# A change to a kernel

A Trainium2 kernel in Tile for eight cores. Each change is traced through the code before it is run; then its result is given, and at the end why.

## The inputs

From the reference program:

~~~python
kernel_name = 'mk_decoder_preln_d1_seqx_r4_21a4c3'
~~~

The reference program's inputs, by name, type and shape, before any split over the cores:

~~~text
x: bfloat16 [16, 256, 512]
ctx_2048: bfloat16 [16, 256, 512]
L0_attn_Wqkv: bfloat16 [1536, 512]
L0_attn_bqkv: bfloat16 [1536]
L0_attn_Wo: bfloat16 [512, 512]
L0_attn_bo: bfloat16 [512]
L0_xattn_ssm_kernel: bfloat16 [32, 512]
L0_xattn_D: bfloat16 [32]
L0_ffn_gate_w: bfloat16 [8, 512]
L0_ffn_w1: bfloat16 [8, 512, 2048]
L0_ffn_b1: bfloat16 [8, 2048]
L0_ffn_w2: bfloat16 [8, 2048, 512]
L0_ffn_b2: bfloat16 [8, 512]
~~~

## The kernel

This version passes the check below. Lines that stand in the diff are not repeated here, as marked.

~~~python
import numpy as np
import ml_dtypes
import concourse.bass as bass
import concourse.tile as tile
from concourse import mybir
BF = mybir.dt.bfloat16
F32 = mybir.dt.float32
U32 = mybir.dt.uint32
ALU = mybir.AluOpType
ACTF = mybir.ActivationFunctionType
AX = mybir.AxisListType
GROUPS = [list(range(8))]
EPS = 1e-5
def input_shard_spec():
    ax = ("core_a", "core_b", "hbm")
    return {"x": (ax, None, None), "ctx_2048": (ax, None, None)}
def _consts():
    ident = np.eye(128, dtype=np.float32)
    q = np.arange(128)[:, None]
    k = np.arange(128)[None, :]
    mask = np.where(k > q, -1e30, 0.0).astype(np.float32)
    rot = np.zeros((128, 128), np.float32)
    for h in range(4):
        for d in range(16):
            rot[h * 32 + d + 16, h * 32 + d] = -1.0
            rot[h * 32 + d, h * 32 + d + 16] = 1.0
    p = np.arange(16, dtype=np.float32)
    theta = np.power(np.float32(10000.0), -(np.float32(2.0) ** p) / np.float32(32)).astype(np.float32)
    pos = np.arange(1, 257, dtype=np.float32)[:, None]
    c = pos * theta
    ang = np.concatenate([c, c], axis=-1)
    cos = np.tile(np.cos(ang).T, (4, 1)).astype(np.float32)
    sin = np.tile(np.sin(ang).T, (4, 1)).astype(np.float32)
    return np.concatenate([ident, mask, rot, cos, sin], axis=1).astype(ml_dtypes.bfloat16)
def _ap(view, dims, extra=0):
    return bass.AP(view.tensor, view.offset + extra, [list(view.ap[0])] + [list(d) for d in dims])
def kernel(tc, ins, outs):
    nc = tc.nc
    x, ctx = ins["x"], ins["ctx_2048"]
    wqkv, bqkv, wo, bo = ins["L0_attn_Wqkv"], ins["L0_attn_bqkv"], ins["L0_attn_Wo"], ins["L0_attn_bo"]
    ssm, dvec = ins["L0_xattn_ssm_kernel"], ins["L0_xattn_D"]
    gate_w, w1, b1, w2, b2 = (ins["L0_ffn_" + n] for n in ("gate_w", "w1", "b1", "w2", "b2"))
    out = outs[0]
    cdram = nc.inline_tensor(_consts(), name="consts_tab")
    iota_dram = nc.inline_tensor(np.tile(np.arange(8, dtype=np.float32), (128, 1)), name="iota_tab")
    pe, dve, act, pool = nc.tensor, nc.vector, nc.scalar, nc.gpsimd
    keep = tc.alloc_tile_pool(name="keep", bufs=1)
    dram = tc.alloc_tile_pool(name="dram", bufs=1, space=bass.MemoryType.DRAM)
    early = tc.alloc_tile_pool(name="early", bufs=1)
    ps_sc = tc.alloc_tile_pool(name="ps_sc", bufs=1, space=bass.MemoryType.PSUM)
    ps_g = tc.alloc_tile_pool(name="ps_g", bufs=4, space=bass.MemoryType.PSUM)
    order = tc.manual_schedule()
    order.__enter__()
    ones = keep.tile([128, 128], BF, name="ones")
    ones_m = keep.tile([128, 128], BF, name="ones_m")
    ones_f = keep.tile([128, 128], F32, name="ones_f")
    epst = keep.tile([128, 1], F32, name="epst")
    xn3 = keep.tile([128, 4, 512], BF, name="xn3")
    warm = xn3[:, 0, :]
    pool.memset(warm, 0.5)
    pool.memset(epst[:], EPS)
    cst = keep.tile([128, 896], BF, name="cst")
    x_sb = keep.tile([128, 4, 512], BF, name="x_sb")
    c_sb = early.tile([128, 4, 512], BF, name="c_sb")
    w_sb = [early.tile([128, 4, 512], BF, name="w_sb", bufs=3) for i in range(3)]
    kp = early.tile([32, 640], BF, name="kp")
    d_sb = early.tile([32, 1], BF, name="d_sb")
# ... lines 68 to 74 stand in the diff
    xr = x.rearrange("b (u p) d -> p (b u) d", p=128)
    wr = lambda i: wqkv[512 * i : 512 * i + 512, :].rearrange("(r p) c -> p r c", p=128)
    nc.sync.dma_start(out=x_sb[:, 0:2, :], in_=xr[:, 0:2, :])
    nc.scalar.dma_start(out=cst[:, 0:384], in_=cdram[:, 0:384])
# ... lines 79 to 87 stand in the diff
    pool.memset(kp[:, 0:128], 0.0)
    pool.tensor_tensor(out=kp[:, 128:129], in0=kp[:, 128:129], in1=d_sb[:], op=ALU.add)
    pool.dma_start(out=pad[:], in_=kp[:])
    pool.memset(ones[:], 1.0)
    pool.memset(ones_m[:], 1.0 / 512)
    pool.memset(ones_f[:], 1.0)
# ... lines 94 to 100 stand in the diff
    for i in range(4):
        src = bass.AP(pad.tensor if hasattr(pad, "tensor") else pad, i * 8 * 640 + 1, [[1, 128], [640, 8], [1, 512]])
        nc.sync.dma_start(out=G[:, 8 * i : 8 * i + 8, :], in_=src)
        if i == 2:
            wo_sb = early.tile([128, 4, 512], BF, name="w_sb", bufs=3)
            nc.sync.dma_start(out=wo_sb[:], in_=wo.rearrange("(r p) c -> p r c", p=128))
    ident = cst[:, 0:128]
    maskd = cst[:, 128:256]
    rot = cst[:, 256:384]
    cos = _ap(cst[:, 384:640], [[0, 2], [1, 256]])
    sin = _ap(cst[:, 640:896], [[0, 2], [1, 256]])
    def heat(n):
        ps = ps_g.tile([128, 512], F32, name="g")
        for _ in range(n):
            pe.matmul(ps[:], warm[:, 0:128], warm, start=True, stop=True)
    def evac(eng, o, i):
        if eng == "A":
            act.copy(o, i)
        elif eng == "P":
            pool.tensor_copy(o, i)
        else:
            dve.tensor_copy(o, i)
    xnT = early.tile([128, 4, 512], BF, name="xnT")
    mv = early.tile([128, 4, 2], F32, name="mv")
    rs = early.tile([128, 4], F32, name="rs")
    xns = [early.tile([128, 512], BF, name=f"xn{t}") for t in range(4)]
    WT = early.tile([128, 4, 1536], BF, name="WT")
    WoT = early.tile([128, 4, 512], BF, name="WoT")
    def ln1_stats(hh):
        for tt in (2 * hh, 2 * hh + 1):
            st = early.tile([128, 6], F32, name="st", bufs=2)
            dve.bn_stats(st[:], x_sb[:, tt, :])
            dve.bn_aggr(mv[:, tt, :], st[:])
        rsl = rs[:, 2 * hh : 2 * hh + 2]
        act.activation(rsl, mv[:, 2 * hh : 2 * hh + 2, 1], ACTF.Ln, bias=epst[:])
        act.activation(rsl, rsl, ACTF.Exp, scale=-0.5)
    def ln1_apply(tt):
        dve.tensor_scalar(xns[tt][:], x_sb[:, tt, :], mv[:, tt, 0:1], rs[:, tt : tt + 1], ALU.subtract, ALU.mult)
    def trans4(src, dst, eng):
        tp = ps_g.tile([128, 4, 128], BF, name="g")
        for ct in range(4):
            pe.transpose(tp[:, ct, :], src(ct), ident)
        evac(eng, dst, tp[:])
    def xtrans(tt, eng):
        trans4(lambda ct: xns[tt][:, ct * 128 : ct * 128 + 128], xnT[:, :, tt * 128 : tt * 128 + 128], eng)
    def wtrans(j, eng):
        trans4(lambda ct: w_sb[j // 4][:, j % 4, ct * 128 : ct * 128 + 128], WT[:, :, j * 128 : j * 128 + 128], eng)
    def wotrans(r, eng):
        trans4(lambda ct: wo_sb[:, r, ct * 128 : ct * 128 + 128], WoT[:, :, r * 128 : r * 128 + 128], eng)
    qkT = [None] * 8
    v3 = lambda t: t[:].rearrange("p (b s) -> p b s", b=2)
    rope = {}
    def proj1(j):
        ps = ps_g.tile([128, 512], F32, name="g")
        for ct in range(4):
            pe.matmul(ps[:], WT[:, ct, j * 128 : j * 128 + 128], xnT[:, ct, :], start=ct == 0, stop=ct == 3)
        qs = early.tile([128, 512], BF, name="qs", bufs=2)
        act.activation(qs[:], ps[:], ACTF.Identity, bias=bq_sb[:, j : j + 1])
        qc = early.tile([128, 512], BF, name="qc", bufs=3)
        pool.tensor_tensor(out=v3(qc), in0=v3(qs), in1=cos, op=ALU.mult)
        qn = early.tile([128, 512], BF, name="qn", bufs=3)
        dve.tensor_tensor(out=v3(qn), in0=v3(qs), in1=sin, op=ALU.mult)
        rope[j] = (qc, qn)
    def proj2(j):
        qc, qn = rope[j]
        ps2 = ps_g.tile([128, 512], F32, name="g")
        pe.matmul(ps2[:], rot, qn[:], start=True, stop=True)
        qt = early.tile([128, 512], BF, name=f"qk{j}")
        dve.tensor_tensor(out=qt[:], in0=ps2[:], in1=qc[:], op=ALU.add)
        qkT[j] = qt
    V = early.tile([128, 4, 512], BF, name="V")
    def vproj(tt, eng):
        ps = ps_g.tile([128, 512], F32, name="g")
        for ct in range(4):
            pe.matmul(ps[:], xnT[:, ct, tt * 128 : tt * 128 + 128], WT[:, ct, 1024:1536], start=ct == 0, stop=ct == 3)
        evac(eng, V[:, tt, :], ps[:])
    ctxT = early.tile([128, 4, 12, 64], BF, name="ctxT")
    crs = [None] * 4
    def crev(tt):
        crs[tt] = early.tile([128, 4, 128], BF, name="cr", bufs=2)
        dve.tensor_copy(crs[tt][:], _ap(c_sb[:, tt, 127:128], [[128, 4], [-1, 128]]))
    def ctrans(tt, eng):
        b, hh = tt // 2, tt % 2
        tp = ps_g.tile([128, 4, 128], BF, name="g")
        for ct in range(4):
            pe.transpose(tp[:, ct, :], crs[tt][:, ct, :], ident)
        o = _ap(ctxT[:, 0, 0, b * 32 + hh * 16 : b * 32 + hh * 16 + 1], [[768, 4], [1, 16], [64, 8]])
        evac(eng, o, tp[:].rearrange("p m (h i) -> p m h i", i=8))
    kv = [None] * 4
    def ctail():
        dve.tensor_copy(ctxT[:, :, 8:12, :], ctxT[:, :, 0:4, :])
    def pairs(mt, eng):
        t = early.tile([128, 5, 512], BF, name=f"kv{mt}")
# ... lines 194 to 200 stand in the diff
            h = 4 * h4 + hi
            for a in range(lt + 1):
                pe.matmul(
                    ps[:, hi, :, :],
                    G[:, h, (lt - a) * 128 : (lt - a) * 128 + 128],
                    _ap(kv[a][:, 0, h : h + 1], [[64, 40], [32, 2]]),
# ... lines 207 to 225 stand in the diff
        tp = ps_g.tile([128, 4, 8], BF, name="g")
        for ct in range(4):
            pe.transpose(tp[:, ct, :], gw_sb[:, ct * 128 : ct * 128 + 128], ident[0:8, 0:8])
        dve.tensor_copy(gwT[:], tp[:])
        tp = ps_g.tile([128, 128], BF, name="g")
        pe.transpose(tp[:], b1_sb[:], ident)
# ... lines 232 to 246 stand in the diff
        nm = negm[r % 3]
        for u in range(2):
            lo, hi = (0, 128) if u == 0 else (128, 384)
# ... lines 250 to 255 stand in the diff
            pe.transpose(tp[:, u, :], negm[r % 3][:, u, :], ident)
# ... lines 257 to 280 stand in the diff
        for kt in range(2):
            for num in range(2):
                for g in range(4):
                    p = PT[g // 2]
                    rhs = p[:, g % 2, 0:256] if kt == 0 else p[:, g % 2, 256:384]
                    c = 256 * num + (0 if kt == 0 else 128)
                    h0 = (4 * j + g) * 32
                    lhsT = V[:, 2 * b + kt, h0 : h0 + 32] if num == 0 else ones[:, 0:32]
                    pe.matmul(
                        yp[32 * g : 32 * g + 32, c : c + (256 if kt == 0 else 128)],
                        lhsT,
                        rhs,
                        start=(kt == 0 and num == 0),
                        stop=(kt == 1 and num == 1),
                        tile_position=(0, 32 * g),
                    )
        rec = early.tile([128, 256], F32, name="rec", bufs=2)
        act.activation(rec[:], yp[:, 256:512], ACTF.Ln)
# ... lines 299 to 464 stand in the diff
    part = keep.tile([128, 8], F32, name="part")
    dve.tensor_copy(part[:], ps[:])
    allp = keep.tile([128, 8, 8], F32, name="allp")
    with tc.collective(replica_groups=GROUPS, shared_outs=[allp[:]], sems=1) as cc:
        (recv,) = cc.sems
        inc = cc.remote_dma_broadcast_einops(allp[:], part[:], remote_sem=recv, repeat="R p f -> S p R f")
        cc.wait_inc(recv, inc, acquire=[allp[:]])
    tot = keep.tile([128, 8], F32, name="tot")
    dve.tensor_reduce(out=tot[:], in_=allp[:].rearrange("p r e -> p e r"), axis=AX.X, op=ALU.add)
    mx = keep.tile([128, 8], F32, name="mx")
    ix = keep.tile([128, 8], U32, name="ix")
    dve.max(out=mx[:], in_=tot[:])
    dve.max_index(out=ix[:], in_max=mx[:], in_values=tot[:])
    early.release()
    ffn = tc.alloc_tile_pool(name="ffn", bufs=1, reuse_waits="tile")
    W1 = [ffn.tile([128, 4, 2048], BF, name=f"W1_{e}") for e in range(2)]
    W2 = [ffn.tile([128, 16, 512], BF, name=f"W2_{e}") for e in range(2)]
    hT = [ffn.tile([128, 16, 512], BF, name=f"hT{e}") for e in range(2)]
    b2s = ffn.tile([128, 2, 512], BF, name="b2s")
# ... lines 484 to 491 stand in the diff
            nc.sync.dma_start(out=W2[k][:, 4 * c : 4 * c + 4, :], in_=src[:, 4 * c : 4 * c + 4, :])
    for k in range(2):
        nc.sync.dma_start(out=b2s[:, k, :], in_=b2[bass.ds(es[k], 1), :].to_broadcast([128, 512]))
    ixf = keep.tile([128, 8], F32, name="ixf")
    dve.tensor_copy(ixf[:], ix[:])
    lsel = []
    b1s = []
    for k in range(2):
        oh = keep.tile([128, 8], F32, name=f"oh{k}")
        dve.tensor_scalar(oh[:], iota[:], ixf[:, k : k + 1], None, ALU.is_equal)
        t = keep.tile([128, 16, 8], F32, name=f"b1m{k}")
        dve.tensor_tensor(out=t[:], in0=b1T[:].rearrange("p e f -> p f e"), in1=_ap(oh[:], [[0, 16], [1, 8]]), op=ALU.mult)
        bs = keep.tile([128, 16], F32, name=f"b1s{k}")
        dve.tensor_reduce(out=bs[:], in_=t[:], axis=AX.X, op=ALU.add)
        b1s.append(bs)
        t2 = keep.tile([128, 4, 8], F32, name=f"lgm{k}")
        dve.tensor_tensor(out=t2[:], in0=lg[:], in1=_ap(oh[:], [[0, 4], [1, 8]]), op=ALU.mult)
        ls_ = keep.tile([128, 4], F32, name=f"ls{k}")
        dve.tensor_reduce(out=ls_[:], in_=t2[:], axis=AX.X, op=ALU.add)
        lsel.append(ls_)
    ld = keep.tile([128, 4], F32, name="ld")
    dve.tensor_tensor(out=ld[:], in0=lsel[0][:], in1=lsel[1][:], op=ALU.subtract)
    th = keep.tile([128, 4], F32, name="th")
    act.activation(th[:], ld[:], ACTF.Tanh, scale=0.5)
    rw = keep.tile([128, 2, 4], F32, name="rw")
    dve.tensor_scalar(rw[:, 0, :], th[:], 0.5, 0.5, ALU.mult, ALU.add)
    dve.tensor_scalar(rw[:, 1, :], th[:], -0.5, 0.5, ALU.mult, ALU.add)
    for e in range(2):
        for ft in range(16):
            ps = ps_g.tile([128, 512], F32, name="g")
            for kt in range(4):
                pe.matmul(ps[:], W1[e][:, kt, ft * 128 : ft * 128 + 128], xn3[:, kt, :], start=kt == 0, stop=kt == 3)
            act.activation(hT[e][:, ft, :], ps[:], ACTF.Gelu_apprx_tanh, bias=b1s[e][:, ft : ft + 1])
    res = []
    for tt in range(4):
        b, u = tt // 2, tt % 2
        tp = ps_g.tile([128, 4, 128], BF, name="g")
        for lt in range(4):
            pe.transpose(tp[:, lt, :], x1T[b][:, lt, u * 128 : u * 128 + 128], ident)
        r = ffn.tile([128, 512], F32, name="res", bufs=2)
        r2 = ffn.tile([128, 512], F32, name=f"resb{tt}")
        dve.scalar_tensor_tensor(
            out=r[:], in0=b2s[:, 0, :], scalar=rw[:, 0, tt : tt + 1], in1=tp[:].rearrange("p a b -> p (a b)"), op0=ALU.mult, op1=ALU.add
        )
        dve.scalar_tensor_tensor(
# ... lines 537 to 562 stand in the diff
    ps_sc.release()
    dram.release()
    keep.release()
~~~

## The check

Each version is built for the chip and then run in the instruction-level simulator with its race detector on. The run must end, and the outputs must be finite and agree with the reference within bounds. A version can fail by a data race, a semaphore race, a deadlock, NaN or inf, wrong values, a read of memory that it has not written, or a refusal by the build. The simulator fills memory that was never written with NaN and refuses most reads of bytes that still belong to an earlier tile. Tile gives a tile its slot at its first write; tiles of one tag take their slots in the order in which the code first writes them, while other ready work may be reordered; a deadlock over slots is found when the kernel is built.

## Change 1, to the kernel above

~~~diff
--- before.py
+++ after.py
@@ -68,7 +68,8 @@
     pad = dram.tile([32, 640], BF, name="pad")
     G = early.tile([128, 32, 512], BF, name="G")
     bq_sb = keep.tile([128, 12], F32, name="bq_sb")
-    bo_sb = keep.tile([128, 4], F32, name="bo_sb")
+    bo_sb = early.tile([1, 512], BF, name="bo_sb")
+    bop = keep.tile([128, 512], BF, name="bop")
     b1_sb = early.tile([128, 128], BF, name="b1_sb")
     gw_sb = early.tile([8, 512], BF, name="gw_sb")
     iota = keep.tile([128, 8], F32, name="iota")
@@ -79,9 +80,10 @@
     nc.sync.dma_start(out=x_sb[:, 2:4, :], in_=xr[:, 2:4, :])
     nc.scalar.dma_start(out=w_sb[0][:], in_=wr(0))
     nc.sync.dma_start(out=w_sb[1][:], in_=wr(1))
+    nc.sync.dma_start(out=c_sb[:], in_=ctx.rearrange("b (u p) d -> p (b u) d", p=128))
     nc.scalar.dma_start(out=cst[:, 384:896], in_=cdram[:, 384:896])
     nc.sync.dma_start(out=w_sb[2][:], in_=wr(2))
-    nc.sync.dma_start(out=c_sb[:], in_=ctx.rearrange("b (u p) d -> p (b u) d", p=128))
+    act.preload_act_table_set("natural_log_exp_and_others")
     pool.dma_start(out=kp[:, 128:640], in_=ssm[:, :])
     pool.dma_start(out=d_sb[:], in_=dvec[:].unsqueeze(1))
     pool.dma_start(out=bq_sb[:], in_=bqkv.rearrange("(r p) -> p r", p=128), allow_slow_non_contiguous=True)
@@ -94,7 +96,8 @@
     negm = [early.tile([128, 2, 128], BF, name=f"negm{r}") for r in range(3)]
     for r in range(3):
         pool.memset(negm[r][:], 0.0)
-    pool.dma_start(out=bo_sb[:], in_=bo.rearrange("(r p) -> p r", p=128), allow_slow_non_contiguous=True)
+    pool.memset(bop[:], 0.0)
+    pool.dma_start(out=bo_sb[:], in_=bo[:].unsqueeze(0))
     pool.dma_start(out=b1_sb[:], in_=b1.rearrange("e (f p) -> (e f) p", p=128))
     pool.dma_start(out=gw_sb[:], in_=gate_w[:, :])
     pool.dma_start(out=iota[:], in_=iota_dram[:])
@@ -194,7 +197,7 @@
         base = ctxT[:, mt, 0, 0:1]
         eng.tensor_tensor(out=t[:], in0=_ap(base, [[0, 5], [1, 512]]), in1=_ap(base, [[64, 5], [1, 512]]), op=ALU.mult)
         kv[mt] = t
-    Y = [keep.tile([128, 2, 40, 32], BF, name=f"Y{lt}") for lt in range(4)]
+    Y = keep.tile([128, 4, 2, 2, 640], BF, name="Y")
     def conv(lt, h4, eng):
         ps = ps_g.tile([128, 4, 40, 2], F32, name="g")
         for hi in range(4):
@@ -207,19 +210,15 @@
                     start=a == 0,
                     stop=a == lt,
                 )
-        o = _ap(Y[lt][:, 0, 0, 4 * h4 : 4 * h4 + 1], [[1, 4], [32, 40], [1280, 2]])
+        o = _ap(Y[:, lt, 0, h4 // 4, 4 * (h4 % 4) : 4 * (h4 % 4) + 1], [[1, 4], [16, 40], [1280, 2]])
         evac(eng, o, ps[:])
-    bop = keep.tile([128, 4], F32, name="bop")
     def bo_prep():
         bv_bf = early.tile([128, 4], BF, name="bv_bf")
         dve.tensor_copy(bv_bf[:], bq_sb[:, 8:12])
-        tpb = ps_g.tile([128, 4], F32, name="g")
-        for lt in range(4):
-            for j in range(4):
-                pe.matmul(
-                    tpb[:, lt : lt + 1], WoT[:, j, lt * 128 : lt * 128 + 128], bv_bf[:, j : j + 1], start=j == 0, stop=j == 3
-                )
-        dve.tensor_tensor(out=bop[:], in0=tpb[:], in1=bo_sb[:], op=ALU.add)
+        tpb = ps_g.tile([128, 512], F32, name="g")
+        for j in range(4):
+            pe.matmul(tpb[0:1, :], bv_bf[:, j : j + 1], WoT[:, j, :], start=j == 0, stop=j == 3)
+        dve.tensor_tensor(out=bop[0:1, :], in0=tpb[0:1, :], in1=bo_sb[:], op=ALU.add)
     gwT = keep.tile([128, 4, 8], BF, name="gwT")
     b1T = keep.tile([128, 8, 16], F32, name="b1T")
     def gate_prep():
@@ -232,15 +231,21 @@
         dve.tensor_copy(b1T[:].rearrange("p e f -> p (e f)"), tp[:])
     yT = [early.tile([128, 4, 256], BF, name=f"yT{b}") for b in range(2)]
     rounds = [(b, j) for b in range(2) for j in range(4)]
-    def s_half(r, hf):
+    def qk(r):
         b, j = rounds[r]
-        qT, kT, t0 = qkT[j], qkT[4 + j], b * 256
+        return qkT[j], qkT[4 + j], b * 256
+    def hrows(hf):
+        return [slice(64 * hf + 32 * gi, 64 * hf + 32 * gi + 32) for gi in range(2)]
+    def s_mm(r, hf):
+        qT, kT, t0 = qk(r)
         sc = ps_sc.tile([128, 2, 512], F32, name="s1")
-        rows = [slice(32 * (2 * hf + gi), 32 * (2 * hf + gi) + 32) for gi in range(2)]
-        for gi, pr in enumerate(rows):
-            pe.matmul(sc[:, gi, 0:128], qT[pr, t0 : t0 + 128], kT[pr, t0 : t0 + 128], start=True, stop=False)
-        for gi, pr in enumerate(rows):
-            pe.matmul(sc[:, gi, 128:384], qT[pr, t0 + 128 : t0 + 256], kT[pr, t0 : t0 + 256], start=False, stop=False)
+        mm = []
+        for gi, pr in enumerate(hrows(hf)):
+            mm.append((sc[:, gi, 0:128], qT[pr, t0 : t0 + 128], kT[pr, t0 : t0 + 128], True, False))
+        for gi, pr in enumerate(hrows(hf)):
+            mm.append((sc[:, gi, 128:384], qT[pr, t0 + 128 : t0 + 256], kT[pr, t0 : t0 + 256], False, False))
+        return sc, mm
+    def s_post(r, hf, sc):
         for gi in range(2):
             o = _ap(sc[:, gi, 0:128], [[256, 2], [1, 128]])
             pe.matmul(o, ident, _ap(maskd, [[0, 2], [1, 128]]), start=False, stop=True)
@@ -250,6 +255,43 @@
             dve.tensor_reduce(
                 out=_ap(nm[:, u, 64 * hf : 64 * hf + 1], [[32, 2]]), in_=sc[:, :, lo:hi], axis=AX.X, op=ALU.max, negate=True
             )
+    def st_mm(r, hf):
+        qT, kT, t0 = qk(r)
+        s2 = ps_sc.tile([128, 2, 512], F32, name="s2")
+        mm = []
+        for gi, pr in enumerate(hrows(hf)):
+            mm.append((s2[:, gi, 0:256], kT[pr, t0 : t0 + 128], qT[pr, t0 : t0 + 256], True, False))
+        for gi, pr in enumerate(hrows(hf)):
+            mm.append((s2[:, gi, 256:384], kT[pr, t0 + 128 : t0 + 256], qT[pr, t0 + 128 : t0 + 256], False, False))
+        return s2, mm
+    def st_post(r, hf, s2, mT):
+        for gi, pr in enumerate(hrows(hf)):
+            pe.matmul(s2[:, gi, 0:256], ones[pr, :], mT[pr, :], start=False, stop=False)
+        for gi, pr in enumerate(hrows(hf)):
+            pe.matmul(s2[:, gi, 256:384], ones[pr, :], mT[pr, 128:256], start=False, stop=True)
+        pt = early.tile([128, 2, 384], BF, name="pt", bufs=4)
+        act.activation(pt[:], s2[:, :, 0:384], ACTF.Exp, scale=float(1.0 / np.sqrt(np.float32(32))))
+        dv = _ap(pt[:, 0, 0:1], [[384, 2], [256, 2], [1, 128]])
+        pool.affine_select(dv, dv, [[0, 2], [0, 2], [1, 128]], ALU.is_ge, 0.0, base=0, channel_multiplier=-1)
+        return pt
+    def emit(mm):
+        for o, l, rr, st, sp in mm:
+            pe.matmul(o, l, rr, start=st, stop=sp)
+    def s_half(r, hf):
+        sc, mm = s_mm(r, hf)
+        emit(mm)
+        s_post(r, hf, sc)
+    def s_st(r, hf, mT):
+        if r == 7:
+            s2, mm = st_mm(r, 1 - hf)
+            emit(mm)
+            return st_post(r, 1 - hf, s2, mT)
+        sc, ma = s_mm(r + 1, hf)
+        s2, mb = st_mm(r, 1 - hf)
+        emit(ma[:2] + mb[:2] + ma[2:] + mb[2:])
+        pt = st_post(r, 1 - hf, s2, mT)
+        s_post(r + 1, hf, sc)
+        return pt
     def m_transpose(r):
         tp = ps_g.tile([128, 2, 128], BF, name="g")
         for u in range(2):
@@ -257,24 +299,6 @@
         mT = early.tile([128, 256], BF, name="mT", bufs=2)
         dve.tensor_copy(mT[:], tp[:].rearrange("p a b -> p (a b)"))
         return mT
-    def st_half(r, hf, mT):
-        b, j = rounds[r]
-        qT, kT, t0 = qkT[j], qkT[4 + j], b * 256
-        s2 = ps_sc.tile([128, 2, 512], F32, name="s2")
-        rows = [slice(32 * (2 * hf + gi), 32 * (2 * hf + gi) + 32) for gi in range(2)]
-        for gi, pr in enumerate(rows):
-            pe.matmul(s2[:, gi, 0:256], kT[pr, t0 : t0 + 128], qT[pr, t0 : t0 + 256], start=True, stop=False)
-        for gi, pr in enumerate(rows):
-            pe.matmul(s2[:, gi, 256:384], kT[pr, t0 + 128 : t0 + 256], qT[pr, t0 + 128 : t0 + 256], start=False, stop=False)
-        for gi, pr in enumerate(rows):
-            pe.matmul(s2[:, gi, 0:256], ones[pr, :], mT[pr, :], start=False, stop=False)
-        for gi, pr in enumerate(rows):
-            pe.matmul(s2[:, gi, 256:384], ones[pr, :], mT[pr, 128:256], start=False, stop=True)
-        pt = early.tile([128, 2, 384], BF, name="pt", bufs=4)
-        act.activation(pt[:], s2[:, :, 0:384], ACTF.Exp, scale=float(1.0 / np.sqrt(np.float32(32))))
-        dv = _ap(pt[:, 0, 0:1], [[384, 2], [256, 2], [1, 128]])
-        pool.affine_select(dv, dv, [[0, 2], [0, 2], [1, 128]], ALU.is_ge, 0.0, base=0, channel_multiplier=-1)
-        return pt
     def av(r, PT):
         b, j = rounds[r]
         yp = ps_g.tile([128, 512], F32, name="g")
@@ -299,166 +323,213 @@
         act.activation(rec[:], rec[:], ACTF.Exp, scale=-1.0)
         dve.tensor_tensor(out=yT[b][:, j, :], in0=yp[:, 0:256], in1=rec[:], op=ALU.mult)
     x1T = [keep.tile([128, 4, 256], BF, name=f"x1T{b}") for b in range(2)]
-    x0s = [keep.tile([128, 4, 256], BF, name=f"x0T{b}") for b in range(2)]
-    sqs = [None] * 4
-    qxs = [keep.tile([128, 4, 384], BF, name=f"qx{b}") for b in range(2)]
-    stat = {}
-    def ln_a(k, src, sq):
-        st = ps_g.tile([128, 2, 256], F32, name="g")
+    C = {}
+    lg = keep.tile([128, 4, 8], F32, name="lg")
+    perm = lambda t: t.rearrange("p l (h i) -> p l i h", i=8)
+    def proj_a1(c):
+        b, u = c
+        ps = ps_g.tile([128, 4, 128], F32, name="g")
+        C[c] = {"ps": ps}
+        for lt in range(4):
+            ls = slice(lt * 128, lt * 128 + 128)
+            pe.matmul(ps[:, lt, :], x_sb[:, 2 * b + u, ls], ident, start=lt == 0, stop=False)
+            pe.matmul(ps[:, lt, :], bop[:, ls], ones[:], start=False, stop=False)
+            for j in range(3):
+                pe.matmul(ps[:, lt, :], WoT[:, j, ls], yT[b][:, j, 128 * u : 128 * u + 128], start=False, stop=False)
+    def proj_a2(c):
+        b, u = c
+        for lt in range(4):
+            ls = slice(lt * 128, lt * 128 + 128)
+            pe.matmul(C[c]["ps"][:, lt, :], WoT[:, 3, ls], yT[b][:, 3, 128 * u : 128 * u + 128], start=False, stop=lt == 3)
+    def proj_b(c):
+        d = C[c]
+        d["x0"] = keep.tile([128, 4, 128], BF, name="x0T", bufs=4)
+        d["sq"] = keep.tile([128, 4, 128], BF, name="sq", bufs=3)
+        act.copy(d["x0"][:].rearrange("p l (i h) -> p l i h", i=8), perm(d["ps"][:]))
+        if c[0] == 0:
+            act.activation(d["sq"][:], d["x0"][:], ACTF.Square)
+        else:
+            dve.tensor_tensor(out=d["sq"][:], in0=d["x0"][:], in1=d["x0"][:], op=ALU.mult)
+    def ln_a(c, src, sq):
+        st = ps_g.tile([128, 2, 128], F32, name="g")
         for lt in range(4):
             pe.matmul(st[:, 0, :], ones_m[:], src[:, lt, :], start=lt == 0, stop=False)
         for lt in range(4):
             pe.matmul(st[:, 1, :], ones_m[:], sq[:, lt, :], start=False, stop=lt == 3)
-        mb = keep.tile([128, 256], BF, name="mb", bufs=2)
-        m2 = keep.tile([128, 256], F32, name="m2", bufs=2)
-        rb = keep.tile([128, 256], BF, name="rb", bufs=2)
+        mb = keep.tile([128, 128], BF, name="mb", bufs=3)
+        m2 = keep.tile([128, 128], F32, name="m2", bufs=3)
+        rb = keep.tile([128, 128], BF, name="rb", bufs=3)
         act.activation(m2[:], st[:, 0, :], ACTF.Square)
         act.copy(mb[:], st[:, 0, :])
         dve.scalar_tensor_tensor(out=m2[:], in0=st[:, 1, :], scalar=EPS, in1=m2[:], op0=ALU.add, op1=ALU.subtract)
         act.activation(m2[:], m2[:], ACTF.Ln)
         act.activation(rb[:], m2[:], ACTF.Exp, scale=-0.5)
-        stat[k] = (mb, rb)
-    def ln_b(k, src, dst):
-        mb, rb = stat[k]
-        xc = keep.tile([128, 4, 256], BF, name="xc", bufs=1)
-        dve.tensor_tensor(out=xc[:], in0=src[:], in1=_ap(mb[:], [[0, 4], [1, 256]]), op=ALU.subtract)
-        dve.tensor_tensor(out=dst, in0=xc[:], in1=_ap(rb[:], [[0, 4], [1, 256]]), op=ALU.mult)
-    def proj(b, lt):
-        if lt == 0:
-            sqs[b] = keep.tile([128, 4, 256], BF, name="sq", bufs=2)
-        x0T, sq = x0s[b], sqs[b]
-        ls = slice(lt * 128, lt * 128 + 128)
-        ps = ps_g.tile([128, 256], F32, name="g")
-        for u in range(2):
-            pe.matmul(ps[:, u * 128 : u * 128 + 128], x_sb[:, 2 * b + u, ls], ident, start=u == 0, stop=False)
-        for j in range(4):
-            pe.matmul(ps[:], WoT[:, j, ls], yT[b][:, j, :], start=False, stop=j == 3)
-        act.activation(
-            x0T[:, lt, :].rearrange("p (i h) -> p i h", i=8),
-            ps[:].rearrange("p (h i) -> p i h", i=8),
-            ACTF.Identity,
-            bias=bop[:, lt : lt + 1],
+        C[c]["mr"] = (mb, rb)
+    def ln_b(c, src, dst):
+        mb, rb = C[c]["mr"]
+        xc = keep.tile([128, 4, 128], BF, name="xc", bufs=2)
+        dve.tensor_tensor(out=xc[:], in0=src, in1=_ap(mb[:], [[0, 4], [1, 128]]), op=ALU.subtract)
+        dve.tensor_tensor(out=dst, in0=xc[:], in1=_ap(rb[:], [[0, 4], [1, 128]]), op=ALU.mult)
+    def ln2_a(c):
+        ln_a(c, C[c]["x0"], C[c]["sq"])
+    def ln2_b(c):
+        qx = C[c]["qx"] = keep.tile([128, 4, 192], BF, name="qx", bufs=2)
+        ln_b(c, C[c]["x0"][:], qx[:, :, 0:128])
+        dve.tensor_copy(qx[:, :, 128:192], qx[:, :, 0:64])
+    def xa1(c, n):
+        b, u = c
+        A = keep.tile([128, 2, 5, 128], BF, name="A", bufs=2)
+        B = keep.tile([128, 2, 3, 128], BF, name="B", bufs=2)
+        q0 = C[c]["qx"][:, 2 * n, 0:1]
+        y0 = Y[:, 2 * n, b, u, 0:1]
+        dve.tensor_tensor(
+            out=A[:], in0=_ap(y0, [[2560, 2], [128, 5], [1, 128]]), in1=_ap(q0, [[192, 2], [0, 5], [1, 128]]), op=ALU.mult
         )
-        pool.tensor_tensor(out=sq[:, lt, :], in0=x0T[:, lt, :], in1=x0T[:, lt, :], op=ALU.mult)
-    def ln2_a(b):
-        ln_a(b, x0s[b], sqs[b])
-    def ln2_b(b):
-        ln_b(b, x0s[b], qxs[b][:, :, 0:256])
-        dve.tensor_copy(qxs[b][:, :, 256:384], qxs[b][:, :, 0:128])
-    AB = {}
-    def xa1(b, lt):
-        A = keep.tile([128, 5, 256], BF, name="A", bufs=2)
-        B = keep.tile([128, 3, 256], BF, name="B", bufs=2)
-        q0 = qxs[b][:, lt, 0:1]
-        dve.tensor_tensor(
-            out=A[:], in0=Y[lt][:, b, :, :].rearrange("p (d i) h -> p d (i h)", d=5), in1=_ap(q0, [[0, 5], [1, 256]]), op=ALU.mult
-        )
-        dve.tensor_tensor(
+        (pool if c[0] == 0 or n == 0 else dve).tensor_tensor(
             out=B[:],
-            in0=Y[lt][:, b, 8:32, :].rearrange("p (d i) h -> p d (i h)", d=3),
-            in1=_ap(q0, [[32, 3], [1, 256]], extra=32),
+            in0=_ap(y0, [[2560, 2], [128, 3], [1, 128]], extra=128),
+            in1=_ap(q0, [[192, 2], [16, 3], [1, 128]], extra=16),
             op=ALU.mult,
         )
-        AB[b, lt] = (A, B)
-    def xa2(b, lt):
-        if lt == 0:
-            sqs[2 + b] = keep.tile([128, 4, 256], BF, name="sq", bufs=2)
-        A, B = AB[b, lt]
-        ps = ps_g.tile([128, 256], F32, name="g")
-        pe.matmul(ps[:], ident, x0s[b][:, lt, :], start=True, stop=False)
-        pe.matmul(ps[:], ident, A[:, 0, :], start=False, stop=False)
-        for d in range(1, 5):
-            n = 32 * (8 - d)
-            pe.matmul(ps[:, 32 * d : 256], ident, A[:, d, 0:n], start=False, stop=False)
-            pe.matmul(ps[:, 0 : 32 * d], ident, A[:, d, n:256], start=False, stop=False)
-        for d in range(3):
-            pe.matmul(ps[:], ident, B[:, d, :], start=False, stop=d == 2)
-        act.copy(x1T[b][:, lt, :], ps[:])
-        act.activation(sqs[2 + b][:, lt, :], ps[:], ACTF.Square)
-    def ln3_a(b):
-        ln_a(2 + b, x1T[b], sqs[2 + b])
-    def ln3_b(b):
-        ln_b(2 + b, x1T[b], xn3[:, :, b * 256 : b * 256 + 256])
-    heat(9)
+        C[c]["AB", n] = (A, B)
+    def xa2(c, n):
+        A, B = C[c]["AB", n]
+        if n == 1:
+            C[c]["px"] = ps_g.tile([128, 4, 128], F32, name="g")
+        ps = C[c]["px"]
+        for q in range(2):
+            lt = 2 * n + q
+            pe.matmul(ps[:, lt, :], ident, C[c]["x0"][:, lt, :], start=True, stop=False)
+            pe.matmul(ps[:, lt, :], ident, A[:, q, 0, :], start=False, stop=False)
+            for d in range(1, 5):
+                k = 16 * (8 - d)
+                pe.matmul(ps[:, lt, 16 * d : 128], ident, A[:, q, d, 0:k], start=False, stop=False)
+                pe.matmul(ps[:, lt, 0 : 16 * d], ident, A[:, q, d, k:128], start=False, stop=False)
+            for d in range(3):
+                pe.matmul(ps[:, lt, :], ident, B[:, q, d, :], start=False, stop=d == 2)
+    def xa3(c):
+        b, u = c
+        o = x1T[b][:, :, 128 * u : 128 * u + 128]
+        sq = C[c]["sq3"] = keep.tile([128, 4, 128], BF, name="sq", bufs=3)
+        act.copy(perm(o), C[c]["px"][:].rearrange("p l (i h) -> p l i h", i=8))
+        if c[0] == 0:
+            act.activation(sq[:], o, ACTF.Square)
+        else:
+            dve.tensor_tensor(out=sq[:], in0=o, in1=o, op=ALU.mult)
+    def ln3_a(c):
+        b, u = c
+        ln_a(c, x1T[b][:, :, 128 * u : 128 * u + 128], C[c]["sq3"])
+    def ln3_b(c):
+        b, u = c
+        tt = 2 * b + u
+        ln_b(c, x1T[b][:, :, 128 * u : 128 * u + 128], xn3[:, :, 128 * tt : 128 * tt + 128])
+    def logits(c):
+        tt = 2 * c[0] + c[1]
+        ps = ps_g.tile([128, 8], F32, name="g")
+        for lt in range(4):
+            pe.matmul(ps[:], xn3[:, lt, tt * 128 : tt * 128 + 128], gwT[:, lt, :], start=lt == 0, stop=lt == 3)
+        dve.tensor_copy(lg[:, tt, :], ps[:])
+    heat(8)
     ln1_stats(0)
     ln1_stats(1)
     wtrans(0, "A")
     wtrans(1, "A")
     ln1_apply(0)
     ln1_apply(1)
-    xtrans(0, "D")
+    xtrans(0, "A")
     xtrans(1, "A")
     ln1_apply(2)
     ln1_apply(3)
-    wtrans(4, "A")
+    wtrans(4, "D")
     xtrans(2, "D")
     xtrans(3, "A")
     wtrans(5, "D")
     proj1(0)
+    crev(0)
+    crev(1)
     proj1(4)
     wtrans(2, "A")
-    wtrans(6, "D")
+    ctrans(0, "D")
     proj2(0)
+    wtrans(6, "A")
+    ctrans(1, "D")
     proj1(1)
+    crev(2)
+    crev(3)
     proj2(4)
-    proj1(5)
     L = lambda f, *a: (lambda: f(*a))
-    convs = [L(conv, lt, h4, "AD"[h4 % 2]) for lt in range(4) for h4 in range(8)]
-    Q = [None] * 8
-    Q[0] = [L(s_half, 0, 0), L(proj2, 1), L(wtrans, 3, "A"), L(s_half, 0, 1), L(proj2, 5), L(wtrans, 7, "D")]
-    Q[0] += [L(wtrans, 8, "A"), L(wtrans, 9, "D"), L(wtrans, 10, "A"), L(wtrans, 11, "D"), L(proj1, 2), L(proj1, 6)]
+    convs = [L(conv, lt, h4, "DAAA"[(lt + h4) % 4]) for h4 in range(8) for lt in range(4)]
+    cv = iter(convs)
+    K = lambda n: [next(cv) for _ in range(n)]
+    lead = [L(s_half, 0, 0), L(proj1, 5), L(ctrans, 2, "D"), L(ctrans, 3, "A"), L(ctail), L(s_half, 0, 1), L(pairs, 3, pool)]
+    lead += [L(proj2, 1), L(wtrans, 3, "A"), L(proj2, 5), L(wtrans, 7, "D"), L(pairs, 0, dve)]
+    lead += [L(wtrans, 8, "A"), L(wtrans, 9, "D"), L(wtrans, 10, "A"), L(wtrans, 11, "D"), L(proj1, 2), L(proj1, 6)]
+    c00, c01, c10, c11 = (0, 0), (0, 1), (1, 0), (1, 1)
     fills = [
-        [L(vproj, 0, "A"), L(crev, 0), L(vproj, 1, "A"), L(crev, 1), L(proj2, 2), L(proj2, 6), L(ctrans, 0, "A")],
-        [L(ctrans, 1, "A"), L(proj1, 3), L(crev, 2), L(proj1, 7), L(crev, 3), L(proj2, 3), L(proj2, 7), L(ctrans, 2, "A"), L(ctrans, 3, "A"), L(ctail), L(pairs, 0, dve), L(pairs, 1, dve)],
-        [L(vproj, 2, "A"), L(vproj, 3, "A"), convs[0], L(pairs, 2, dve), L(pairs, 3, pool), convs[1], convs[2], convs[3], convs[4], convs[5]],
-        convs[6:12] + [L(wotrans, 0, "A"), L(wotrans, 1, "D"), L(wotrans, 2, "A"), L(wotrans, 3, "D"), L(bo_prep), L(gate_prep)],
-        convs[12:22],
-        [L(proj, 0, 0), convs[22], L(proj, 0, 1), convs[23], L(proj, 0, 2), convs[24], L(proj, 0, 3), L(ln2_a, 0), convs[25], convs[26], convs[27], L(ln2_b, 0)],
-        [L(xa1, 0, 0), convs[28], L(xa1, 0, 1), L(xa2, 0, 0), convs[29], L(xa1, 0, 2), L(xa2, 0, 1), convs[30], convs[31]],
-        [L(xa1, 0, 3), L(xa2, 0, 2), L(xa2, 0, 3), L(ln3_a, 0), L(ln3_b, 0)],
+        [[L(vproj, 0, "A")], [L(vproj, 1, "A"), L(proj2, 2)], [L(proj2, 6), L(pairs, 1, dve)], [L(proj1, 3)]],
+        [[L(proj1, 7)], [L(vproj, 2, "A"), L(proj2, 3), L(vproj, 3, "A")], [L(proj2, 7), L(pairs, 2, dve)], K(2)],
+        [K(1), K(4), K(1), K(2)],
+        [K(1), K(3), [L(wotrans, 0, "A"), L(wotrans, 1, "A")], [L(wotrans, 2, "A"), L(wotrans, 3, "A")] + K(1) + [L(bo_prep), L(gate_prep)]],
+        [K(1), K(3), K(1), K(1) + [L(proj_a1, c00), L(proj_a2, c00), L(proj_b, c00), L(proj_a1, c01), L(proj_a2, c01), L(proj_b, c01)]],
+        [[L(ln2_a, c00)], [L(ln2_a, c01)] + K(2), K(1) + [L(ln2_b, c00)], [L(xa1, c00, 1), L(xa1, c00, 0)] + K(2)],
+        [K(1), [L(xa2, c00, 1), L(xa2, c00, 0)], [L(ln2_b, c01)] + K(2), [L(xa3, c00)] + K(2)],
+        [K(1), [L(xa1, c01, 1), L(xa1, c01, 0), L(ln3_a, c00)], [L(xa2, c01, 1)], [L(xa2, c01, 0)]],
     ]
+    assert next(cv, None) is None
+    Q = [lead]
     for f in Q[0]:
         f()
     pend = None
     for r in range(8):
-        fl = list(fills[r])
-        def fill(n):
-            for _ in range(n):
-                if fl:
-                    fl.pop(0)()
-        k = (len(fl) + 3) // 4
+        f0, f1, f2, f3 = fills[r]
         mT = m_transpose(r)
-        fill(k)
-        pts = [st_half(r, 0, mT)]
-        if r < 7:
-            s_half(r + 1, 0)
-        fill(k)
-        pts.append(st_half(r, 1, mT))
-        if r < 7:
-            s_half(r + 1, 1)
-        fill(k)
+        for f in f0:
+            f()
+        p1 = s_st(r, 0, mT)
+        for f in f1:
+            f()
+        p0 = s_st(r, 1, mT)
+        pts = [p0, p1]
+        for f in f2:
+            f()
         if pend is not None:
             av(*pend)
-        fill(len(fl))
+        for f in f3:
+            f()
         pend = (r, pts)
     av(*pend)
-    for lt in range(4):
-        proj(1, lt)
-    ln2_a(1)
-    ln2_b(1)
-    xa1(1, 0)
-    for lt in range(4):
-        if lt < 3:
-            xa1(1, lt + 1)
-        xa2(1, lt)
-    ln3_a(1)
-    ln3_b(1)
-    lg = keep.tile([128, 4, 8], F32, name="lg")
-    ps = ps_g.tile([128, 4, 8], F32, name="g")
-    for tt in range(4):
-        for lt in range(4):
-            pe.matmul(ps[:, tt, :], xn3[:, lt, tt * 128 : tt * 128 + 128], gwT[:, lt, :], start=lt == 0, stop=lt == 3)
-    dve.tensor_copy(lg[:], ps[:])
+    proj_a1(c10)
+    proj_a1(c11)
+    xa3(c01)
+    proj_a2(c10)
+    proj_b(c10)
+    proj_a2(c11)
+    proj_b(c11)
+    ln3_b(c00)
+    ln2_a(c10)
+    ln3_a(c01)
+    ln2_a(c11)
+    logits(c00)
+    ln2_b(c10)
+    xa1(c10, 1)
+    xa1(c10, 0)
+    xa2(c10, 1)
+    ln2_b(c11)
+    xa2(c10, 0)
+    xa3(c10)
+    xa1(c11, 1)
+    xa1(c11, 0)
+    xa2(c11, 1)
+    ln3_a(c10)
+    ln3_b(c01)
+    xa2(c11, 0)
+    xa3(c11)
+    logits(c01)
+    ln3_b(c10)
+    ln3_a(c11)
+    logits(c10)
+    ln3_b(c11)
+    logits(c11)
     ps = ps_g.tile([128, 8], F32, name="g")
     for tt in range(4):
         pe.matmul(ps[:], ones_f[:], lg[:, tt, :], start=tt == 0, stop=tt == 3)
@@ -484,8 +555,9 @@
     es = [nc.sync.value_load(ix[0:1, k : k + 1], min_val=0, max_val=7) for k in range(2)]
     for k in range(2):
         src = w1[bass.ds(es[k], 1), :, :].rearrange("o (c p) f -> p (o c) f", p=128)
-        for c in range(4):
-            nc.sync.dma_start(out=W1[k][:, :, c * 512 : c * 512 + 512], in_=src[:, :, c * 512 : c * 512 + 512])
+        cs = (0, 256, 512, 1024, 1536, 2048) if k == 0 else (0, 1024, 2048)
+        for c0, c1 in zip(cs, cs[1:]):
+            nc.sync.dma_start(out=W1[k][:, :, c0:c1], in_=src[:, :, c0:c1])
     for k in range(2):
         src = w2[bass.ds(es[k], 1), :, :].rearrange("o (f p) d -> p (o f) d", p=128)
         for c in range(4):
@@ -537,26 +609,30 @@
             out=r2[:], in0=b2s[:, 1, :], scalar=rw[:, 1, tt : tt + 1], in1=r[:], op0=ALU.mult, op1=ALU.add
         )
         res.append(r2)
+    ov = out.rearrange("(r b) (u p) d -> b u p r d", b=2, u=2)
     for tt in range(4):
-        cur = res[tt]
-        for e in range(2):
+        b, u = tt // 2, tt % 2
+        cols = [(0, 512)] if tt < 3 else [(0, 256), (256, 512)]
+        ps = ps_g.tile([128, 512], F32, name="g")
+        for ft in range(16):
+            pe.matmul(ps[:], hT[0][:, ft, tt * 128 : tt * 128 + 128], W2[0][:, ft, :], start=ft == 0, stop=ft == 15)
+        mid = ffn.tile([128, 512], F32, name="mid", bufs=2)
+        dve.scalar_tensor_tensor(out=mid[:], in0=ps[:], scalar=rw[:, 0, tt : tt + 1], in1=res[tt][:], op0=ALU.mult, op1=ALU.add)
+        for c0, c1 in cols:
+            w = c1 - c0
             ps = ps_g.tile([128, 512], F32, name="g")
             for ft in range(16):
-                pe.matmul(ps[:], hT[e][:, ft, tt * 128 : tt * 128 + 128], W2[e][:, ft, :], start=ft == 0, stop=ft == 15)
-            nxt = ffn.tile([128, 512], F32 if e == 0 else BF, name=f"o{e}", bufs=2)
+                pe.matmul(ps[:, 0:w], hT[1][:, ft, tt * 128 : tt * 128 + 128], W2[1][:, ft, c0:c1], start=ft == 0, stop=ft == 15)
+            fin = ffn.tile([128, w], BF, name=f"fin{tt}_{c0}")
             dve.scalar_tensor_tensor(
-                out=nxt[:], in0=ps[:], scalar=rw[:, e, tt : tt + 1], in1=cur[:], op0=ALU.mult, op1=ALU.add
+                out=fin[:], in0=ps[:, 0:w], scalar=rw[:, 1, tt : tt + 1], in1=mid[:, c0:c1], op0=ALU.mult, op1=ALU.add
             )
-            cur = nxt
-        every = ffn.tile([128, 8, 512], BF, name="every", bufs=3)
-        with tc.collective(replica_groups=GROUPS, shared_outs=[every[:]], sems=1) as cc:
-            (recv,) = cc.sems
-            inc = cc.remote_dma_broadcast_einops(every[:], cur[:], remote_sem=recv, repeat="R p f -> S p R f")
-            cc.wait_inc(recv, inc, acquire=[every[:]])
-        b, u = tt // 2, tt % 2
-        ov = out.rearrange("(r b) (h i) d -> b i h r d", b=2, i=8)
-        for i in range(4):
-            nc.sync.dma_start(out=ov[b, 4 * u + i], in_=every[32 * i : 32 * i + 32, :, :])
+            every = ffn.tile([128, 8, w], BF, name=f"every{w}", bufs=2)
+            with tc.collective(replica_groups=GROUPS, shared_outs=[every[:]], sems=1) as cc:
+                (recv,) = cc.sems
+                inc = cc.remote_dma_broadcast_einops(every[:], fin[:], remote_sem=recv, repeat="R p f -> S p R f")
+                cc.wait_inc(recv, inc, acquire=[every[:]])
+            nc.sync.dma_start(out=ov[b, u][:, :, c0:c1], in_=every[:])
     order.__exit__(None, None, None)
     ffn.release()
     ps_g.release()
~~~

### Trace

1. Hunks in diff order.
 - `bo_sb` becomes [1,512] BF in `early`; `bop` becomes [128,512] BF in `keep`.
 - The `c_sb` DMA moves ahead of `w_sb[2]`; an ACT table preload is added.
 - `bop` gets a Pool memset; the `bo_sb` DMA changes shape.
 - `Y` is one tile [128,4,2,2,640]; `conv` and `bo_prep` write in new shapes.
 - Scores split into `s_mm/s_post/st_mm/st_post`, merged in `s_st` (tags s1, s2, pt).
 - Projection, LN2, cross stage and LN3 run per 128-token chunk (tags x0T, sq, mb, m2, rb, xc, qx, A, B, g).
 - Fill lists, tail order and `logits` are rewritten.
 - W1 DMAs are recut; the output loop uses `mid`, `fin…`, `every512`, `every256` and a natural-order `ov`.

2. Is the bias right? `tpb[0:1, :]` has lhsT [128,1] and rhs `WoT[:, j, :]` [128,512], so row 0 holds bv·WoT over j=0..3: one fp32 bank. DVE adds `bo_sb` (PSUM plus SBUF, one PSUM input) into `bop[0:1, :]`. Rows 1–127 come from `pool.memset(bop[:], 0.0)`. Then `bop[:, ls]` against `ones` sums over partitions, giving bop[0,d] on every token. `wotrans` 0–3 precede `bo_prep` in r=3; the first reader, `proj_a1(c00)`, is in r=4 f3. All bytes are written first.

3. Q/K availability. The lead needs qkT[0] and qkT[4]; `proj2(0)` and `proj2(4)` precede it. `s_st(0,0)` reads round 1: qkT[1], qkT[5] come from the lead, with `proj1(5)` ahead of `proj2(5)`. In r=1, round 2 needs 2 and 6: r0 f1 and f2. In r=2, round 3 needs 3 and 7: r1 f1 and f2, with `proj1(3)` in r0 f3 and `proj1(7)` in r1 f0. WT columns 0,4,1,5,2,6,3,7 are each transposed before their proj1, and 8–11 before `vproj`. At most two rope pairs are live against bufs=3.

4. Does the merged score order collide in PSUM? `sc` and `s2` are [128,2,512] fp32, two banks each; with four g banks that makes 8. For hf=0, ma uses rows 0 and 32 into s1 banks 0 and 1; mb uses rows 64 and 96 into s2 banks 0 and 1. `ma[2:]` and `mb[2:]` return each row tile to its own bank, and `ones[pr]` stays with the same row tile. The Trainium skill's PSUM page warns of different row tiles in one bank; here each bank of a live score tile sees one 32-row tile, and in `s1` after it the full-row `ident` matmul, which shares row groups with them all. First writes carry True on columns 0:128 or 0:256; later columns carry False and find cleared bits. No collision follows.

5. Halves: `s_st(r,0)` returns half 1 and `s_st(r,1)` half 0; `pts = [p0, p1]` restores `PT[g // 2]`. Four `pt` slots hold rounds r-1 and r, and `av(*pend)` frees two before the next round. For r=7 the branch issues only `st_mm`.

6. Context and conv. `crev(0)`, `crev(1)` fill both `cr` slots; `ctrans(0)` and `ctrans(1)` come before `crev(2)` and `crev(3)`. `ctrans(2)`, `ctrans(3)`, `ctail` precede `pairs`. The first conv pair, (lt 0,h4 0) and (1,0), runs in r1 f3 after kv0 and kv1; kv2 is made in r1 f2, kv3 in the lead. K counts: 2+8+5+6+5+5+1=32, so the assert holds.

7. `Y` index: lt stride 2560, b 1280, u 640. `conv` writes h%16 at stride 1, the 40 entries at 16 and b at 1280. The u=0 half needs h4=0..3, the first 16 convs; 24 are done when `xa1(c00, ·)` runs in r5 f3. The u=1 half needs h4=4..7, the last 16; the last is r7 f0, and `xa1(c01, ·)` is r7 f1. No unwritten read.

8. Cross arithmetic. A reads five runs of 128, ending at 640. B starts at 128, runs three; q starts at 16 with step 16, last index 16+32+127=175, below 192. `qx[128:192]` copies four groups of 16. In `xa2`, d=1 gives k=112 into 16:128 and 16 values into 0:16; d=4 gives 64 and 64. Each lt starts with `start=True`; that clears the bits of the whole bank, yet earlier lt groups are finished, and only bits are cleared, not data. In `proj_a1` only lt=0 starts, and later regions overwrite on clear bits, then accumulate through `proj_a2`.

9. Token order: `perm` maps h*8+i to i*16+h for x0, and `xa3` maps it back, so x1T and xn3 are natural. `ov[b, u]` is [p,r,d], matching `every` [128,8,w]. Agreement holds end to end.

10. Rotating slots. sq order: 00, 01, xa3 00, xa3 01, 10, 11, xa3 10, xa3 11. The fourth reuses the slot read by `ln2_a(c00)`; the fifth `ln2_a(c01)`; the sixth `ln3_a(c00)`; the seventh and eighth those read by `ln2_a(c10)` and `ln3_a(c01)`. Each reader is called earlier. For mb/rb, the sixth needs `ln3_b(c00)`, called before; the eighth, in `ln3_a(c11)`, comes after `ln3_b(c01)`. qx, A and B likewise: `xa1(c11,1)` follows `xa2(c10,1)`.

11. Can g deadlock? `px` of c01 opens in r7 f2; then yp6, yp7, the c10 and c11 projections follow before `xa3(c01)`. Live together: px, yp7, ps10, ps11, which is four. Even if ps11 took px's slot, the ACT copy in `xa3(c01)` needs only earlier PE work, so PE would wait and then proceed. No cycle.

12. Attention order: `av(3)` in r4 comes after f2 and before f3, so yT[0] j=3 exists for `proj_a2(c00)`. `av(7)` precedes the tail. All four `logits` calls write `lg` before the `ones_f` matmul.

13. Sync queue: wo still waits for a w_sb slot; `wtrans(3)` in the lead does not need wo or G[24:32], so the queue moves on.

14. Space: keep changes by sq −1024, mb/m2/rb −1024, qx −3072 and bop about +1000. ffn changes by fin 4096 against o1 2048, `every` stays 24576. Early gains 1024, less than keep loses. No growth at either peak.

15. Output loop: tt=3 splits columns 0:256 and 256:512; ps[:,0:w], W2 slice, fin and mid slice all have width w. `every512` reuses a slot at tt=2, which `shared_outs` declares to the collective, as do the two `every256` slots. W1 cuts cover 0 to 2048 for both k. Lines 484–491 and 537 on leave nothing undecided.

16. No fault was found. The riskiest new access is ps11 while px is still open; the four-slot count and the independent ACT copy in `xa3(c01)` close it. The remaining doubt is the builder's acceptance of `preload_act_table_set`, about which the Trainium skill does not say. The forecast is that the version will pass.

Verdict before the run: it passes the check (chance of passing: 82 in 100).

### Result

The version passed the check.

## Why change 1 passed

A near version deadlocked:

~~~text
concourse.bass_interp.DeadlockException: Deadlock detected!
Tile mb_1851 (needed by I-1855, InstTensorCopy from kernel.py::356) is waiting for a slot of tag 'mb' (without tag= or offset=, a tile's tag is its name) of pool 'keep' (bufs=2); all of that tag's slots are held by mb_1748, mb_1803.
If the tiles on a line above must be live at the same time, raise bufs= for their tag or give some of them another tag.
Core 0, ins I-1856, InstTensorScalarPtr from kernel.py::357 deadlocked waiting for instruction I-1855, InstTensorCopy from kernel.py::356 to complete in instruction I-1856
[cut]
~~~

From that version to this one (the hunks that bear on the fault; 7 others are left out):

~~~diff
--- before.py
+++ after.py
@@ -350,7 +357,7 @@
         for lt in range(4):
             pe.matmul(st[:, 1, :], ones_m[:], sq[:, lt, :], start=False, stop=lt == 3)
-        mb = keep.tile([128, 128], BF, name="mb", bufs=2)
-        m2 = keep.tile([128, 128], F32, name="m2", bufs=2)
-        rb = keep.tile([128, 128], BF, name="rb", bufs=2)
+        mb = keep.tile([128, 128], BF, name="mb", bufs=3)
+        m2 = keep.tile([128, 128], F32, name="m2", bufs=3)
+        rb = keep.tile([128, 128], BF, name="rb", bufs=3)
         act.activation(m2[:], st[:, 0, :], ACTF.Square)
         act.copy(mb[:], st[:, 0, :])
@@ -427,48 +437,45 @@
     ln1_apply(0)
     ln1_apply(1)
+    xtrans(0, "A")
+    xtrans(1, "A")
     ln1_apply(2)
     ln1_apply(3)
-    crev(0)
-    xtrans(0, "D")
-    xtrans(1, "A")
-    crev(1)
+    wtrans(4, "D")
     xtrans(2, "D")
     xtrans(3, "A")
-    wtrans(4, "A")
+    wtrans(5, "D")
+    proj1(0)
+    crev(0)
+    crev(1)
+    proj1(4)
+    wtrans(2, "A")
     ctrans(0, "D")
+    proj2(0)
+    wtrans(6, "A")
     ctrans(1, "D")
-    proj1(0)
-    wtrans(5, "A")
-    proj1(4)
+    proj1(1)
     crev(2)
     crev(3)
-    wtrans(2, "A")
-    wtrans(6, "D")
-    proj2(0)
-    ctrans(2, "D")
-    proj1(1)
     proj2(4)
-    ctrans(3, "D")
-    ctail()
-    proj1(5)
     L = lambda f, *a: (lambda: f(*a))
-    convs = [L(conv, lt, h4, "AD"[h4 % 2]) for lt in range(4) for h4 in range(8)]
-    Q = [None] * 8
-    Q[0] = [L(s_half, 0, 0), L(pairs, 3, pool), L(proj2, 1), L(wtrans, 3, "A"), L(s_half, 0, 1), L(proj2, 5), L(wtrans, 7, "D")]
-    Q[0] += [L(wtrans, 8, "A"), L(wtrans, 9, "D"), L(wtrans, 10, "A"), L(wtrans, 11, "D"), L(proj1, 2), L(proj1, 6)]
-    c00, c01, c10, c11 = (0, 0), (0, 1), (1, 0), (1, 1)
+    convs = [L(conv, lt, h4, "DAAA"[(lt + h4) % 4]) for h4 in range(8) for lt in range(4)]
     cv = iter(convs)
     K = lambda n: [next(cv) for _ in range(n)]
+    lead = [L(s_half, 0, 0), L(proj1, 5), L(ctrans, 2, "D"), L(ctrans, 3, "A"), L(ctail), L(s_half, 0, 1), L(pairs, 3, pool)]
+    lead += [L(proj2, 1), L(wtrans, 3, "A"), L(proj2, 5), L(wtrans, 7, "D"), L(pairs, 0, dve)]
+    lead += [L(wtrans, 8, "A"), L(wtrans, 9, "D"), L(wtrans, 10, "A"), L(wtrans, 11, "D"), L(proj1, 2), L(proj1, 6)]
+    c00, c01, c10, c11 = (0, 0), (0, 1), (1, 0), (1, 1)
     fills = [
-        [[L(vproj, 0, "A"), L(vproj, 1, "A")], [L(pairs, 0, dve), L(proj2, 2)], [L(proj2, 6)], K(2)],
-        [K(1) + [L(proj1, 3)], [L(proj1, 7)] + K(1), [L(proj2, 3)], [L(vproj, 2, "A"), L(proj2, 7), L(pairs, 1, dve)] + K(1)],
-        [K(1) + [L(vproj, 3, "A")], K(2), [L(pairs, 2, dve)] + K(2), K(2)],
-        [K(2), K(2), [L(wotrans, 0, "A"), L(wotrans, 1, "D")], [L(wotrans, 2, "A"), L(wotrans, 3, "D")] + K(1) + [L(bo_prep), L(gate_prep)]],
-        [K(2), K(1), K(1), K(1) + [L(proj_a, c00, 0), L(proj_a, c00, 1), L(proj_b, c00), L(proj_a, c01, 0), L(proj_a, c01, 1), L(proj_b, c01)]],
-        [[L(ln2_a, c00)] + K(1), K(1), [L(ln2_a, c01)] + K(1), K(1)],
-        [K(1), [L(ln2_b, c00)], K(1), K(2)],
-        [K(1), [L(ln2_b, c01)], K(1) + [L(xa1, c00, 0)], [L(xa2, c00, 0), L(xa1, c00, 1)]],
+        [[L(vproj, 0, "A")], [L(vproj, 1, "A"), L(proj2, 2)], [L(proj2, 6), L(pairs, 1, dve)], [L(proj1, 3)]],
+        [[L(proj1, 7)], [L(vproj, 2, "A"), L(proj2, 3), L(vproj, 3, "A")], [L(proj2, 7), L(pairs, 2, dve)], K(2)],
+        [K(1), K(4), K(1), K(2)],
+        [K(1), K(3), [L(wotrans, 0, "A"), L(wotrans, 1, "A")], [L(wotrans, 2, "A"), L(wotrans, 3, "A")] + K(1) + [L(bo_prep), L(gate_prep)]],
+        [K(1), K(3), K(1), K(1) + [L(proj_a1, c00), L(proj_a2, c00), L(proj_b, c00), L(proj_a1, c01), L(proj_a2, c01), L(proj_b, c01)]],
+        [[L(ln2_a, c00)], [L(ln2_a, c01)] + K(2), K(1) + [L(ln2_b, c00)], [L(xa1, c00, 1), L(xa1, c00, 0)] + K(2)],
+        [K(1), [L(xa2, c00, 1), L(xa2, c00, 0)], [L(ln2_b, c01)] + K(2), [L(xa3, c00)] + K(2)],
+        [K(1), [L(xa1, c01, 1), L(xa1, c01, 0), L(ln3_a, c00)], [L(xa2, c01, 1)], [L(xa2, c01, 0)]],
     ]
     assert next(cv, None) is None
+    Q = [lead]
     for f in Q[0]:
         f()
@@ -492,37 +499,30 @@
         pend = (r, pts)
     av(*pend)
-    xa2(c00, 1)
-    proj_a(c10, 0)
-    proj_a(c10, 1)
+    proj_a1(c10)
+    proj_a1(c11)
+    xa3(c01)
+    proj_a2(c10)
     proj_b(c10)
-    xa3(c00)
-    proj_a(c11, 0)
-    proj_a(c11, 1)
+    proj_a2(c11)
     proj_b(c11)
-    xa1(c01, 0)
+    ln3_b(c00)
     ln2_a(c10)
-    xa2(c01, 0)
+    ln3_a(c01)
     ln2_a(c11)
-    xa1(c01, 1)
+    logits(c00)
     ln2_b(c10)
-    xa2(c01, 1)
-    xa3(c01)
-    ln3_a(c00)
+    xa1(c10, 1)
     xa1(c10, 0)
-    xa2(c10, 0)
-    ln3_a(c01)
-    xa1(c10, 1)
     xa2(c10, 1)
     ln2_b(c11)
+    xa2(c10, 0)
     xa3(c10)
+    xa1(c11, 1)
     xa1(c11, 0)
-    ln3_b(c00)
-    xa2(c11, 0)
-    xa1(c11, 1)
+    xa2(c11, 1)
     ln3_a(c10)
     ln3_b(c01)
-    xa2(c11, 1)
+    xa2(c11, 0)
     xa3(c11)
-    logits(c00)
     logits(c01)
     ln3_b(c10)
~~~

The likeliest break is the `mb` tag, with `rb` beside it. `ln_a` writes a slot, and only the later `ln_b` of that chunk frees it. The order of calls and `bufs=3` keep it right.

The near version had `bufs=2`. Its calls ran `ln2_a(c10)`, `ln2_a(c11)`, `ln2_b(c10)`, `ln3_a(c00)`, `ln3_a(c01)`, and only then `ln2_b(c11)` and `ln3_b(c00)`. At `ln3_a(c01)` two tiles were live: those of `ln2_a(c11)` and `ln3_a(c00)`, likely mb_1748 and mb_1803. The copy I-1855 had no slot for mb_1851. The DVE instruction I-1856 waited for that copy, and the DVE calls that would free a slot stand behind it. The rule, that a tile waits until a slot of its tag is free, is the message's.

In this version `ln3_a(c00)` runs in the last round and `ln3_b(c00)` precedes `ln2_a(c10)`. The most tiles live at once is three, after `ln2_a(c11)`: those of `ln2_a(c10)`, `ln3_a(c01)` and `ln2_a(c11)`. `bufs=3` holds them. By the same count, two slots would block `ln2_a(c11)`, since `ln2_b(c10)` comes after it (not run).

On a chip. No chip run of this version is shown, and a pass in the simulator leaves that open.

The trace in hindsight. Step 10 decided it. Its `mb`/`rb` count is right for the sixth tile, which needs `ln3_b(c00)`, called before; the eighth comes after `ln3_b(c01)`. It left out the fourth, fifth and seventh, whose readers `ln2_b(c00)`, `ln2_b(c01)` and `ln2_b(c10)` are also called before. Step 16 named `ps11` beside `px` as the riskiest access; the near run deadlocked on `mb` instead.

Step 15 is false in "as do the two `every256` slots": two tiles are made over two slots, so none is reused. Step 5's "the branch issues only `st_mm`" is too narrow: for r=7 that branch also runs `st_post`, and leaves out only `s_mm` and `s_post`.

The result settles the doubt about `preload_act_table_set` for the build.

To carry over. When a change reorders chunked stages under a manual schedule, list each tag's tiles in write order with the call that reads each last, and compare the most live at once with `bufs`.
